# A change to a kernel

A Trainium2 kernel in raw Bass. Each change is traced through the code before it is run; then its result is given, and at the end why.

## The kernel

This version passes the check below. Parts that the changes do not touch are left out, as marked.

~~~python
from contextlib import ExitStack
import concourse.bass as bass
from concourse import mybir
F32 = mybir.dt.float32
BF16 = mybir.dt.bfloat16
I32 = mybir.dt.int32
ALU = mybir.AluOpType
ACT = mybir.ActivationFunctionType
AX = mybir.AxisListType
N, E, D = 6250, 106250, 96
DE32 = 32
COPIES = (0, 64, 96)
PART_AT = (0, 64, 96)
P = 128
QT = 4
Q = QT * P
CT = 4 * QT
CHUNK = CT * P
PAIRS = -(-E // (2 * CHUNK))
# ... lines 20 to 25 stand in the diff
NT = GT * GROUPS
# ... lines 27 to 34 stand in the diff
EPS = 1e-5
SLOPE = 0.01
PASSES = 6
EDGE32, EDGE17, PLAIN = "edge32", "edge17", "plain"
KIND = [EDGE32, EDGE32, EDGE17, PLAIN, PLAIN, PLAIN]
IS_MAX = [True, True, False, False, False, False]
HISTOGRAM = {0: "dst", 3: "src"}
def gnn_kernel(nc, x_nodes, x_t, src_t, dst_t, dst_now, dst_before, ea17_t, ea32_t, ea17_rows, ea32_rows,
               w_l0_msg1, w_l0_root1, w_l0_edge1, w_l0_msg2, w_l0_root2, w_l0_edge2,
               w_edge_in, b_edge_in, w_edge_out, w_self, w_neigh, w_l3, out):
    tables = [nc.dram_tensor(f"table{p}", [NP, D], F32).ap() for p in range(PASSES)]
    rows = nc.dram_tensor("scanned_rows", [EP + 1, D], F32).ap()
    keep_sum_d = nc.dram_tensor("keep_sum_d", [1, EP], BF16).ap()
    keep_max_d = nc.dram_tensor("keep_max_d", [1, EP], BF16).ap()
    ordered = nc.dram_tensor("ordered", [EP, ROW], F32).ap()
    ordered_ea = {EDGE32: nc.dram_tensor("ordered_ea32_t", [DE32, EP], F32).ap(),
                  EDGE17: nc.dram_tensor("ordered_ea17_t", [DE32, EP], F32).ap()}
# ... lines 52 to 58 stand in the diff
    bn_dim = nc.vector.BN_STATS_DIM
    ctx = ExitStack()
    with ctx:
        def sb(name, shape, dt=F32):
            return ctx.enter_context(nc.sbuf_tensor(name, shape, dt))
        def sem(name):
            return ctx.enter_context(nc.semaphore(name))
        src_ix = sb("src_ix", [P, 2, CT], I32)
        gath = sb("gath", [P, 2, CT, D])
        ea = sb("ea", [P, 2, CHUNK])
        parts = sb("parts", [P, 2, CHUNK], BF16)
        w_in = sb("w_in", [P, D])
        w_parts = [sb(f"w_parts{n}", [P, D], BF16) for n in range(3)]
# ... lines 72 to 78 stand in the diff
        x_sb = sb("x_sb", [P, NT, D])
        r_sb = sb("r_sb", [P, NT, D])
        agg = sb("agg", [P, 2, GT, D])
        node = sb("node", [P, 2, GT, D])
        node_t = sb("node_t", [D + 1, 2, GN])
        y = sb("y", [P, 2, GT, D])
        v = sb("v", [P, 2, GT, D])
        sq = sb("sq", [P, GT, D])
        moments = sb("moments", [P, GT, bn_dim])
        mean_var = sb("mean_var", [P, 2, GT, 2])
        rstd = sb("rstd", [P, GT])
        eps = sb("eps", [P, 1])
        dev = sb("dev", [P, 2, GT])
        end_ix = sb("end_ix", [P, 2, GT], I32)
        ends = sb("ends", [P, NT], I32)
        ids = sb("ids", [P, 2, TILES], I32)
        part = sb("part", [P, TILES], I32)
        lo = {k: sb(f"lo_{k}", [P, TILES], BF16) for k in ("dst", "src")}
        hi = {k: sb(f"hi_{k}", [P, TILES], BF16) for k in ("dst", "src")}
        flag = sb("flag", [P, TILES])
        keep_s = sb("keep_s", [P, TILES], BF16)
        keep_m = sb("keep_m", [P, TILES], BF16)
# ... lines 101 to 109 left out
        ident = sb("ident", [P, P])
        upper = sb("upper", [P, P])
        ones = sb("ones", [P, P])
        iota_i = sb("iota_i", [P, P], I32)
# ... lines 114 to 116 left out
        unordered = sb("unordered", [P, 1], I32)
        edge_row = sb("edge_row", [P, ROW])
        edge_col = sb("edge_col", [2 * DE32, P])
        dst_all = sb("dst_all", [P, P], I32)
# ... lines 121 to 129 left out
        to = sb("to", [P, 1], I32)
        minus_one = sb("minus_one", [1, 1], I32)
        W = {}
        FIRST_USED = ("msg1", "root1")
        loads = [("msg1", w_l0_msg1), ("root1", w_l0_root1), ("edge1", w_l0_edge1),
                 ("msg2", w_l0_msg2), ("root2", w_l0_root2), ("edge2", w_l0_edge2),
                 ("edge_in_b", b_edge_in), ("edge_out", w_edge_out),
                 ("self", w_self), ("neigh", w_neigh), ("l3", w_l3)]
        for name, ap in loads:
            W[name] = sb(f"w_{name}", list(ap.shape))
        banks = ctx.enter_context(nc.psum_tensor("banks", [P, 8, 512], F32))
        back_ps = [banks[:, b, 0:QT * D] for b in (0, 1)]
        w_ps = [banks[:, b, 0:QT * D] for b in (2, 3)]
        turn_ps = [banks[0:D, b, :] for b in (4, 5)]
# ... lines 144 to 147 left out
        one_lo_ps, edge_col_ps = banks[:, 2, 0:P], banks[0:2 * DE32, 2, 0:P]
        place_ps, count_ps = banks[:, 3, 0:NT], banks[:, 4, 0:NT]
        node_turn_ps = banks[0:D, 2:4, :].rearrange("p b c -> p (b c)")[:, 0:GN]
        y_ps = [banks[:, b, 0:GF] for b in (4, 5)]
        r_ps = [banks[:, b, 0:GF] for b in (6, 7)]
# ... lines 153 to 172 left out
        s_weights = sem("s_weights")
        s_more_weights = sem("s_more_weights")
        s_ids = sem("s_ids")
        s_seq = sem("s_seq")
        s_const = sem("s_const")
        s_split = sem("s_split")
# ... lines 179 to 184 stand in the diff
        s_gath = [sem(f"s_gath{k}") for k in range(8)]
        s_hid_ps = sem("s_hid_ps")
        s_hid = sem("s_hid")
        s_part = [sem(f"s_part{n}") for n in range(3)]
        s_rest = [sem(f"s_rest{n}") for n in range(2)]
        s_w_in = sem("s_w_in")
        s_w_parts = sem("s_w_parts")
        s_w = sem("s_w")
        s_msg = sem("s_msg")
        s_turn = sem("s_turn")
        s_scan = sem("s_scan")
        s_back = sem("s_back")
        s_evac = sem("s_evac")
        s_rows = [sem(f"s_rows{b}") for b in (0, 1)]
# ... lines 199 to 201 left out
        s_deg = sem("s_deg")
        s_prefix = sem("s_prefix")
        s_ends = sem("s_ends")
# ... lines 205 to 211 stand in the diff
        s_node = in_parts("s_node", 1, 2, 6)
        s_nturn = in_parts("s_nturn", 1, 2, 3, 6)
        s_nt = in_parts("s_nt", 1, 2, 3, 6)
        s_mm = in_parts("s_mm", 0, 1, 2, 3, 6)
        s_copied = in_parts("s_copied", 0, 1, 2, 3, 6)
        s_y = in_parts("s_y", 0, 1, 3, 4, 5, 6)
# ... lines 218 to 223 stand in the diff
                pair(i, False, False)
            pair(PAIRS - 1, False, True)
        def over_groups(eng, *stages):
            def step(i, b, known):
                for stage, lag in stages:
                    g = 2 * i + b - lag if known else None
                    if not known or 0 <= g < GROUPS:
                        stage(i + (b - lag) // 2, (b - lag) % 2, known and g < 2)
            for s in range(4):
                step(s // 2, s % 2, True)
            with eng.Fori(2, GPAIRS) as i:
                step(i, 0, False)
                step(i, 1, False)
            for s in range(GROUPS, GROUPS + max(lag for _, lag in stages)):
                step(s // 2, s % 2, True)
        def under(i, k, n):
            return type(i) is int and 8 * i + k < n
        def of_group(table, i, b):
            return table[:, bass.ds((2 * i + b) * GT, GT), :]
        def spread(table, i, b):
            return table[:, bass.ds((2 * i + b) * GT, GT)].unsqueeze(2).to_broadcast([P, GT, D])
# ... lines 245 to 264 stand in the diff
                with sp.Fori(0, TILES) as t:
                    sp.wait_ge(o_tile, t + 1)
                    sp.sem_inc(s_passed, 1)
                    tile = bass.ds(P * t, P)
                    sp.dma_start(edge_row[:, 0:DE32], ea32_rows[tile, :]).then_inc(o_load, 16)
                    sp.dma_start(edge_row[:, DE32:2 * DE32], ea17_rows[tile, :]).then_inc(o_load, 16)
                    sp.dma_start(dst_all[:, :], dst_seq[0:1, tile].to_broadcast([P, P])).then_inc(o_load, 16)
                sp.wait_ge(o_tile, TILES + 1)
                sp.dma_start(ordered_dst[0:1].unsqueeze(0), minus_one[:, :]).then_inc(o_out, 16)
                with sp.Fori(0, TILES) as t:
# ... lines 275 to 278 left out
                    tile = bass.ds(P * t, P)
# ... lines 280 to 282 left out
                    sp.dma_start(ordered_ea[EDGE32][:, tile], edge_col[0:DE32, :]).then_inc(o_out, 16)
                    sp.dma_start(ordered_ea[EDGE17][:, tile], edge_col[DE32:2 * DE32, :]).then_inc(o_out, 16)
                    sp.dma_start(ordered_dst[bass.ds(P * t + 1, P)].unsqueeze(1),
                                 edge_row[:, DST_AT:DST_AT + 1].bitcast(I32)).then_inc(o_out, 16)
                sp.wait_ge(o_ids, TILES + 1)
                sp.dma_start(ordered_src, ids[:, 1, :]).then_inc(o_out, 16)
                sp.wait_ge(o_out, 16 + 48 * TILES + 16)
                sp.dma_start(part[:, :], ordered_dst[1:1 + EP].rearrange("(p n) -> p n", p=P)).then_inc(s_seq, 16)
                sp.dma_start(flag[:, :].bitcast(I32), ordered_dst[0:EP].rearrange("(p n) -> p n", p=P)).then_inc(s_seq, 16)
            def load_edges(to, given, ordered_here, done):
                sp.sem_inc(s_passed, 1)
                with sp.If(out_of_order > 0):
                    sp.dma_start(to, ordered_here).then_inc(done, 16)
                with sp.Else():
                    sp.dma_start(to, given).then_inc(done, 16)
# ... lines 298 to 301 left out
            for p in range(PASSES):
                edge_src = {EDGE32: ea32_t, EDGE17: ea17_t}.get(KIND[p])
                keep_d = keep_max_d if IS_MAX[p] else keep_sum_d
# ... lines 305 to 324 stand in the diff
                        sp.dma_start(keep[:, b, :], keep_d[0:1, at].to_broadcast([D, CHUNK])).then_inc(s_keep[b], 16)
                over_pairs(sp, loads_of_pair)
                n = p + 1
                if p == 0:
                    over_groups(sp, (store_y(n, tables_v[1]), 0))
                elif p == 1:
                    def store_node(i, b, first):
                        sp.wait_ge(s_node[n], 2 * i + b + 1)
                        sp.dma_start(of_group(tables_v[2], i, b), node[:, b, :, :]).then_inc(s_table[n][b], 16)
                    over_groups(sp, (store_node, 0))
                elif p < 5:
                    def store_r(i, b, first):
                        sp.wait_ge(s_y[n], 2 * i + b + 1)
                        sp.dma_start(of_group(tables_v[p + 1], i, b), of_group(r_sb, i, b)).then_inc(s_table[n][b], 16)
                    over_groups(sp, (store_r, 0))
                else:
                    over_groups(sp, (store_y(n, out_v), 0))
            for b in (0, 1):
                sp.wait_ge(s_table[PASSES][b], 16 * GPAIRS)
        @block.gpsimd
        def _(pool):
            pool.memset(ident[:, :], 1.0)
# ... lines 347 to 349 left out
            pool.iota(iota_i[:, :], [[1, P]], base=0, channel_multiplier=0).then_inc(s_const, 1)
            pool.drain()
            pool.tensor_copy(iota_b[:, :], iota_i[:, :]).then_inc(s_const, 1)
            pool.affine_select(out=ident[:, :], in_=ident[:, :], compare_op=ALU.is_equal, fill=0.0, base=0,
                               pattern=[[-1, P]], channel_multiplier=1).then_inc(s_const, 1)
            pool.affine_select(out=upper[:, :], in_=upper[:, :], compare_op=ALU.is_ge, fill=0.0, base=0,
# ... lines 356 to 358 left out
            with pool.If(out_of_order > 0):
# ... lines 360 to 362 left out
                with pool.Fori(0, TILES) as t:
                    pool.wait_ge(o_to, t + 1)
                    pool.sem_inc(s_passed, 1)
                    pool.indirect_dma_start(ordered[:, :], bass.IndirectOffsetOnAxis(ap=to[:, 0:1], axis=0),
# ... lines 367 to 369 left out
            for p in range(PASSES):
                for b in (0, 1):
                    pool.wait_ge(s_table[p][b], 16 * GPAIRS)
                def gather_pair(i, first, last):
                    for b in (0, 1):
                        pool.wait_ge(s_ix[b], 16 * (PAIRS * p + i + 1))
                        for k in range(4):
                            if not first:
                                q = QUARTERS * p + 8 * i + 4 * b + k - 7
                                pool.wait_ge(s_turn if KIND[p] == PLAIN else s_msg, q)
                            pool.sem_inc(s_passed, 1)
                            for t in range(QT * k, QT * k + QT):
                                pool.indirect_dma_start(
                                    gath[:, b, t, :], None, tables[p][:, :],
                                    bass.IndirectOffsetOnAxis(ap=src_ix[:, b, t:t + 1], axis=0),
                                ).then_inc(s_gath[4 * b + k], 16)
# ... lines 386 to 392 stand in the diff
                    if not first:
                        pool.wait_ge({2: s_nturn, 5: s_node}.get(p, s_agg_used)[n], 2 * i + b - 1)
                    pool.tensor_copy(end_ix[:, b, :], ends[:, bass.ds((2 * i + b) * GT, GT)]).then_inc(s_end_ix[n], 1)
                    pool.wait_ge(s_end_ix[n], 2 * i + b + 1)
                    pool.sem_inc(s_passed, 1)
                    for t in range(GT):
                        pool.indirect_dma_start(
                            agg[:, b, t, :], None, rows[:, :],
                            bass.IndirectOffsetOnAxis(ap=end_ix[:, b, t:t + 1], axis=0),
                        ).then_inc(s_agg[n][b], 16)
                over_groups(pool, (gather_ends, 0))
        @block.tensor
# ... lines 405 to 434 stand in the diff
                pe.wait_ge(s_copied[0], GROUPS)
                with pe.Fori(0, QUARTERS) as q:
                    pe.wait_ge(o_hot, q + 1)
                    for t in range(QT):
                        m = pe.matmul(hist_ps, hot_lo[:, 0, t, :], hot_hi[:, 0, t, :], start=t == 0, stop=t == QT - 1)
# ... lines 440 to 443 left out
                with pe.Fori(0, TILES) as t:
                    pe.wait_ge(o_one, t + 1)
                    pe.transpose(one_lo_ps, one_lo[:, :], ident[:, :]).then_inc(o_turn, 1)
                    pe.matmul(count_ps, one_lo[:, :], one_hi[:, :], start=True, stop=True)
                    pe.wait_ge(o_turned, t + 1)
                    pe.matmul(place_ps, one_lo_t[:, :], place[:, :], start=True, stop=True).then_inc(o_found, 1)
                with pe.Fori(0, TILES) as t:
# ... lines 451 to 456 stand in the diff
                if p < 3:
                    pe.wait_ge(s_copied[p], GROUPS)
                def hidden(i, k):
                    b, at = k // 4, k % 4 * Q
                    if at == 0:
                        pe.wait_ge(s_part[2], 2 * i + b + 1)
                    if not under(i, k, 2):
                        pe.wait_ge(s_hid, 8 * i + k - 1)
                    for n in range(3):
                        m = pe.matmul(hid_ps[k % 2], w_parts[n][:, :], parts[:, b, at:at + Q],
                                      start=n == 0, stop=n == 2)
                    m.then_inc(s_hid_ps, 1)
                def edge_rows(i, k):
                    b, at = k // 4, k % 4 * Q
                    if not under(i, k, 2):
                        pe.wait_ge(s_msg, base + 8 * i + k - 1)
                    if KIND[p] == EDGE17:
                        pe.wait_ge(s_hid, 8 * i + k + 1)
                    elif at == 0:
                        pe.wait_ge(s_ea[b], 16 * (PAIRS * p + i + 1))
                    for t in range(QT):
                        if KIND[p] == EDGE17:
                            lhs, w = hid[:, k % 2, t * P:(t + 1) * P], W["edge_out"]
                        else:
                            lhs, w = ea[0:DE32, b, at + t * P:at + (t + 1) * P], W["edge1" if p == 0 else "edge2"]
                        m = pe.matmul(w_ps[k % 2][:, t * D:(t + 1) * D], lhs, w[:, :], start=True, stop=True)
                    m.then_inc(s_w, 1)
                def turn(i, k):
                    if KIND[p] == PLAIN:
                        pe.wait_ge(s_gath[k], 16 * QT * (PAIRS * p + i + 1))
                    else:
                        pe.wait_ge(s_msg, base + 8 * i + k + 1)
                    if not under(i, k, 2):
                        pe.wait_ge(s_scan, base + 8 * i + k - 1)
                    for t in range(QT):
                        if KIND[p] == PLAIN:
                            rows_in = gath[:, k // 4, QT * (k % 4) + t, :]
                        else:
                            rows_in = msg[:, k % 2, t * D:(t + 1) * D]
                        m = pe.transpose(turn_ps[k % 2][:, t * P:(t + 1) * P], rows_in, ident[:, :])
                    m.then_inc(s_turn, 1)
                def turn_back(i, k, first):
                    if first and k < LAG:
# ... lines 500 to 512 stand in the diff
                    if p not in HISTOGRAM or (first and k < 2):
                        return
                    h = k % 2
                    pe.wait_ge(s_hot, hist_base + 8 * i + k - 1)
                    for t in range(QT):
                        m = pe.matmul(hist_ps, hot_lo[:, h, t, :], hot_hi[:, h, t, :],
                                      start=first and k == 2 and t == 0, stop=last and k == 1 and t == QT - 1,
                                      skip_group_check=True)
                    m.then_inc(s_hist, 1)
                if KIND[p] == EDGE17:
# ... lines 523 to 525 left out
                if KIND[p] != PLAIN:
                    edge_rows(0, 0)
                def pair(i, first, last):
                    for k in range(8):
                        if KIND[p] == EDGE17 and not (last and k > 5):
                            hidden(i + (k + 2) // 8, (k + 2) % 8)
                        if KIND[p] != PLAIN and not (last and k == 7):
# ... lines 533 to 537 left out
                for k in range(LAG):
                    if k < 2:
                        count(PAIRS, k, False, True)
                    turn_back(PAIRS, k, False)
# ... lines 542 to 547 left out
                def turn_nodes(i, b, first):
                    if p == 2:
                        pe.wait_ge(s_agg[n][b], 16 * GT * (i + 1))
                    else:
                        pe.wait_ge(s_node[n], 2 * i + b + 1)
                    if not (first and b == 0):
                        pe.wait_ge(s_nt[n], 2 * i + b)
                    for t in range(GT):
# ... lines 556 to 589 stand in the diff
            with act.If(out_of_order > 0):
                with act.Fori(0, TILES) as t:
                    act.wait_ge(o_turn, t + 1)
                    act.activation(one_lo_t[:, :], one_lo_ps, ACT.Copy).then_inc(o_turned, 1)
                with act.Fori(0, TILES) as t:
                    act.wait_ge(o_col_ps, t + 1)
                    act.activation(edge_col[:, :], edge_col_ps, ACT.Copy).then_inc(o_col, 1)
            act.wait_ge(s_const, 5)
            act.dma_start(rows[EP:EP + 1, :], zero_row[:, :]).then_inc(s_rows[1], 16)
            for p in range(PASSES):
                base = QUARTERS * p
                def hidden_relu(i, k):
                    act.wait_ge(s_hid_ps, 8 * i + k + 1)
                    if not under(i, k, 2):
                        act.wait_ge(s_w, base + 8 * i + k - 1)
                    act.activation(hid[0:D, k % 2, :], hid_ps[k % 2], ACT.Relu, bias=W["edge_in_b"][:, 0:1])\
                       .then_inc(s_hid, 1)
                def evacuate(i, k, first):
                    if first and k < LAG:
                        return
                    g8 = (k - LAG) % 8
# ... lines 611 to 623 stand in the diff
                        act.wait_ge(s_ea[b], 16 * (2 * PAIRS + len(COPIES) * (i + 1)))
                    else:
                        act.wait_ge(s_rest[n - 1], 2 * i + b + 1)
                    if n == 0 and not (type(i) is int and i == 0):
                        act.wait_ge(s_hid_ps, 8 * i + 4 * b - 4)
                    act.activation(parts[rows_in, b, :], ea[rows_in, b, :], ACT.Copy).then_inc(s_part[n], 1)
                if KIND[p] == EDGE17:
# ... lines 631 to 636 stand in the diff
                    for k in range(8):
# ... lines 638 to 644 stand in the diff
                for k in range(LAG):
                    evacuate(PAIRS, k, False)
                n = p + 1
                if p == 0:
                    act.wait_ge(s_deg, 2)
                    act.activation(roots[:, :, :], norms[:, :, :], ACT.Sqrt).then_inc(s_roots, 1)
# ... lines 651 to 670 stand in the diff
                    act.wait_ge(s_var[n], 2 * i + b + 1)
                    act.activation(dev[:, b, :], mean_var[:, b, :, 1], ACT.Sqrt, bias=eps[:, 0:1]).then_inc(s_dev[n], 1)
                stages = {0: [(take_turned, 0), (leave, 1)],
                          1: [(deviation, 0), (take_turned, 1), (leave, 2)],
                          2: [(take_turned, 0), (deviation, 1)],
                          4: [(deviation, 0)],
                          5: [(take_turned, 0), (deviation, 1)]}.get(p)
                if stages:
                    over_groups(act, *stages)
        @block.vector
        def _(ve):
            ve.memset(eps[:, :], EPS)
            ve.memset(w_in[DE32:COPIES[1], :], 0.0)
            ve.memset(hid[D:D + 1, :, :], 1.0)
            ve.memset(node_t[D:D + 1, :, :], 1.0).then_inc(s_const, 1)
            ve.wait_ge(s_seq, 32)
            ve.tensor_tensor(keep_s[:, :], part[:, :], flag[:, :].bitcast(I32), ALU.is_lt)
            ve.drain()
# ... lines 689 to 696 stand in the diff
                ve.tensor_copy(hi[k][:, :], tile_ids)
                ve.tensor_copy(lo[k][:, :], place_ids)
                ve.drain()
            def quarter_hots(side, h, q):
                at = bass.ds(q * QT, QT)
                ve.tensor_tensor(hot_lo[:, h, :, :], lo[side][:, at].unsqueeze(2).to_broadcast([P, QT, P]),
                                 iota_b[:, :].unsqueeze(1).to_broadcast([P, QT, P]), ALU.is_equal)
                return ve.tensor_tensor(hot_hi[:, h, :, :], hi[side][:, at].unsqueeze(2).to_broadcast([P, QT, NT]),
                                        iota_b[:, 0:NT].unsqueeze(1).to_broadcast([P, QT, NT]), ALU.is_equal)
# ... lines 706 to 717 left out
            with ve.If(out_of_order > 0):
# ... lines 719 to 721 left out
                with ve.Fori(0, QUARTERS) as q:
# ... lines 723 to 731 left out
                with ve.Fori(0, TILES) as t:
                    ve.wait_ge(o_load, 48 * t + 48)
                    for n, at in ((0, DST_AT), (1, SRC_AT)):
                        ve.tensor_copy(edge_row[:, at:at + 1].bitcast(I32), ids[:, n, bass.ds(t, 1)])
                    ve.tensor_scalar(one_lo[:, :], iota_b[:, :], lo["dst"][:, bass.ds(t, 1)], None, ALU.is_equal)
                    ve.tensor_scalar(one_hi[:, :], iota_b[:, 0:NT], hi["dst"][:, bass.ds(t, 1)], None, ALU.is_equal)\
# ... lines 738 to 751 left out
                    ve.tensor_tensor(to[:, :], found[:, :], rank[:, :], ALU.add).then_inc(o_to, 1)
                ve.sem_inc(o_ids, 1)
                with ve.Fori(0, TILES) as t:
                    ve.wait_ge(o_row, 16 * t + 16)
                    ve.tensor_copy(ids[:, 0, bass.ds(t, 1)], edge_row[:, DST_AT:DST_AT + 1].bitcast(I32))
                    ve.tensor_copy(ids[:, 1, bass.ds(t, 1)], edge_row[:, SRC_AT:SRC_AT + 1].bitcast(I32)).then_inc(o_ids, 1)
# ... lines 758 to 768 left out
            ve.wait_ge(s_w_in, 16 * len(COPIES))
            for n in range(3):
                ve.drain()
                ve.tensor_copy(w_parts[n][:, :], w_in[:, :])
                ve.drain()
                if n < 2:
                    ve.tensor_tensor(w_in[:, :], w_in[:, :], w_parts[n][:, :], ALU.subtract)
            ve.memset(parts[DE32:COPIES[1], :, :], 0.0)
            ve.memset(ea[DE32:COPIES[1], :, :], 0.0).then_inc(s_w_parts, 1)
            ve.wait_ge(s_const, 5)
            ve.drain()
            for p in range(PASSES):
                base = QUARTERS * p
                keep_op, take_op = (ALU.min, ALU.max) if IS_MAX[p] else (ALU.mult, ALU.add)
                def message(i, k):
                    ve.wait_ge(s_w, base + 8 * i + k + 1)
                    ve.wait_ge(s_gath[k], 16 * QT * (PAIRS * p + i + 1))
                    if not under(i, k, 2):
                        ve.wait_ge(s_turn, base + 8 * i + k - 1)
                    ve.tensor_tensor(msg[:, k % 2, :], w_ps[k % 2],
                                     gath[:, k // 4, QT * (k % 4):QT * (k % 4) + QT, :].rearrange("p t f -> p (t f)"),
                                     ALU.add if KIND[p] == EDGE32 else ALU.mult).then_inc(s_msg, 1)
                def leave_rest(i, b, n):
                    rows_in = slice(PART_AT[n + 1], P)
                    ve.wait_ge(s_part[n], 2 * i + b + 1)
                    ve.tensor_tensor(ea[rows_in, b, :], ea[rows_in, b, :], parts[rows_in, b, :], ALU.subtract)\
                      .then_inc(s_rest[n], 1)
                def scan_quarter(i, k, first):
                    b, at = k // 4, k % 4 * Q
                    if at == 0:
                        ve.wait_ge(s_keep[b], 16 * (PAIRS * p + i + 1))
                        if not first:
                            ve.wait_ge(s_back, base + 8 * i + k - 4)
                    if first and k == 0:
# ... lines 803 to 811 stand in the diff
                    if p not in HISTOGRAM:
                        return
                    side = HISTOGRAM[p]
                    h = k % 2
                    if not (first and k < 2):
                        ve.wait_ge(s_hist, hist_base + 8 * i + k - 1)
                    quarter_hots(side, h, 8 * i + k).then_inc(s_hot, 1)
                if KIND[p] == EDGE17:
# ... lines 820 to 825 stand in the diff
                    for k in range(8):
                        if KIND[p] != PLAIN and not (last and k == 7):
# ... lines 828 to 834 stand in the diff
                over_pairs(ve, pair)
                if p == 0:
                    ve.wait_ge(s_hist, QUARTERS)
# ... lines 838 to 844 left out
                    ve.scalar_tensor_tensor(below[:, :], below[:, :], -1.0 - EP, has[:, :], ALU.add, ALU.mult)
                    ve.drain()
                    ve.tensor_scalar(ends[:, :], below[:, :], float(EP), None, ALU.add).then_inc(s_ends, 1)
# ... lines 848 to 851 left out
                elif p == 3:
                    ve.wait_ge(s_hist, 2 * QUARTERS)
# ... lines 854 to 860 left out
                if p < 3:
                    ve.wait_ge(s_copied[p], GROUPS)
                def statistics(b):
                    ve.drain()
                    for t in range(GT):
                        ve.bn_stats(moments[:, t, :], v[:, b, t, :])
                    ve.drain()
                    for t in range(GT):
                        last = ve.bn_aggr(mean_var[:, b, t, :], moments[:, t, :])
                    last.then_inc(s_var[n], 1)
                def add_and_rectify(i, b, first):
                    ve.drain()
                    ve.wait_ge(s_agg[n][b], 16 * GT * (i + 1))
                    ve.tensor_tensor(v[:, b, :, :], agg[:, b, :, :], of_group(r_sb, i, b), ALU.add)\
# ... lines 875 to 886 left out
                def dense_sum(i, b, first):
                    products_in = y_ps[b].rearrange("p (t f) -> p t f", f=D)
                    ve.drain()
                    ve.wait_ge(s_mm[n], 2 * i + b + 1)
                    if p == 2:
                        ve.tensor_tensor(v[:, b, :, :], products_in, of_group(r_sb, i, b), ALU.add)\
                          .then_inc(s_copied[n], 1)
                        ve.drain()
                        ve.scalar_tensor_tensor(v[:, b, :, :], v[:, b, :, :], 0.0, of_group(x_sb, i, b), ALU.max, ALU.add)
                    else:
                        ve.tensor_tensor(v[:, b, :, :], products_in, of_group(x_sb, i, b), ALU.add)\
                          .then_inc(s_copied[n], 1)
                    statistics(b)
                def hop(i, b, first):
                    ve.drain()
                    ve.wait_ge(s_agg[n][b], 16 * GT * (i + 1))
# ... lines 903 to 905 left out
                    if p == 3:
                        ve.tensor_tensor(of_group(r_sb, i, b), v[:, b, :, :], spread(dis2, i, b), ALU.mult)\
                          .then_inc(s_y[n], 1)
# ... lines 909 to 913 left out
                def scale_in(i, b, first):
                    ve.wait_ge(s_agg[n][b], 16 * GT * (i + 1))
# ... lines 916 to 919 left out
                def normalise(i, b, first):
# ... lines 921 to 924 left out
                    def scaled(to):
                        for t in range(GT):
                            last = ve.tensor_scalar(to(t), v[:, b, t, :], mean_var[:, b, t, 0:1], rstd[:, t:t + 1],
                                                    ALU.subtract, ALU.mult)
                        return last
                    if p == 1:
                        if not first:
                            ve.wait_ge(s_nturn[n], 2 * i + b - 1)
                            ve.wait_ge(s_copied[n], 2 * i + b - 1)
                            ve.wait_ge(s_table[n][b], 16 * i)
                        scaled(lambda t: node[:, b, t, :]).then_inc(s_node[n], 1)
                    elif p == 5:
                        if not first:
                            ve.wait_ge(s_table[n][b], 16 * i)
                        scaled(lambda t: y[:, b, t, :]).then_inc(s_y[n], 1)
                    else:
                        scaled(lambda t: x_sb[:, bass.ds((2 * i + b) * GT + t, 1), :].rearrange("p a f -> p (a f)"))
                        ve.drain()
                        ve.tensor_tensor(of_group(r_sb, i, b), of_group(x_sb, i, b),
                                         spread(dis if p == 2 else outn, i, b), ALU.mult).then_inc(s_y[n], 1)
# ... lines 945 to 962 left out
    before = np.concatenate([np.full((1,), -1, dst.dtype), dst[:-1]])
# ... lines 964 to 986 left out
~~~

## The check

Each version is built for the chip and then run in the instruction-level simulator with its race detector on. The run must end, and the outputs must be finite and agree with the reference within bounds. A version can fail by a data race, a semaphore race, a deadlock, NaN or inf, wrong values, a read of memory that it has not written, or a refusal by the build. The simulator fills memory that was never written with NaN and refuses most reads of bytes that still belong to an earlier tile.

## Change 1, to the kernel above

~~~diff
--- before.py
+++ after.py
@@ -20,6 +20,7 @@
 EP = PAIRS * 2 * CHUNK
 TILES = EP // P
 QUARTERS = 8 * PAIRS
+STORES = (PAIRS, PAIRS + 3)
 GT = 5
 GROUPS = 10
 GPAIRS = GROUPS // 2
@@ -27,8 +28,8 @@
 NP = NT * P
 GN = GT * P
 GF = GT * D
-SPLIT_AT = {3: (1, 0, 0), 4: (1, 0, 1), 5: (1, 0, 2), 7: (1, 1, 0), 0: (0, 1, 1), 1: (0, 1, 2)}
-LAG = 5
+SPLIT_AT = {2: (1, 0, 0), 3: (1, 0, 1), 4: (1, 0, 2), 6: (1, 1, 0), 7: (1, 1, 1), 0: (0, 1, 2)}
+LAG = 2
 ROW = 2 * DE32 + 2
 SRC_AT, DST_AT = 2 * DE32, 2 * DE32 + 1
 BIG = 3.3895313892515355e38
@@ -52,7 +53,7 @@
     ordered_src = nc.dram_tensor("ordered_src_t", [P, TILES], I32).ap()
     ordered_dst = nc.dram_tensor("ordered_dst", [1 + EP], I32).ap()
     dst_seq = dst_now.rearrange("p n -> (p n)").unsqueeze(0)
-    rows_v = rows[0:EP, :].rearrange("(c p j) f -> p c (j f)", p=P, j=CT)
+    rows_v = rows[0:EP, :].rearrange("(q p j) f -> p q (j f)", p=P, j=QT)
     tables_v = [t.rearrange("(t p) f -> p t f", p=P) for t in tables]
     x_v = x_nodes.rearrange("(t p) f -> p t f", p=P)
     out_v = out.rearrange("(t p) f -> p t f", p=P)
@@ -72,7 +73,7 @@
         keep = sb("keep", [D, 2, CHUNK], BF16)
         msg = sb("msg", [P, 2, QT * D])
         hid = sb("hid", [D + 1, 2, Q])
-        scan = sb("scan", [D, 2, CHUNK])
+        scan = sb("scan", [D + 1, 2, CHUNK])
         back = sb("back", [P, 2, CT * D])
         hot_lo = sb("hot_lo", [P, 2, QT, P], BF16)
         hot_hi = sb("hot_hi", [P, 2, QT, NT], BF16)
@@ -179,6 +180,8 @@
         s_keep_made = sem("s_keep_made")
         s_keep_out = sem("s_keep_out")
         s_x = sem("s_x")
+        s_ones_row = sem("s_ones_row")
+        s_x_t = [sem(f"s_x_t{n}") for n in range(GPAIRS)]
         s_ix = [sem(f"s_ix{b}") for b in (0, 1)]
         s_ea = [sem(f"s_ea{b}") for b in (0, 1)]
         s_keep = [sem(f"s_keep{b}") for b in (0, 1)]
@@ -205,7 +208,6 @@
         s_roots = sem("s_roots")
         def in_parts(name, *which):
             return {n: sem(f"{name}_{n}") for n in which}
-        s_nt_in = [sem(f"s_nt_in{b}") for b in (0, 1)]
         s_end_ix = in_parts("s_end_ix", 1, 2, 3, 4, 5, 6)
         s_agg = {n: [sem(f"s_agg{b}_{n}") for b in (0, 1)] for n in (1, 2, 3, 4, 5, 6)}
         s_agg_used = in_parts("s_agg_used", 1, 2, 4, 5)
@@ -218,6 +220,9 @@
         s_var = in_parts("s_var", 2, 3, 5, 6)
         s_dev = in_parts("s_dev", 2, 3, 5, 6)
         s_table = {n: [sem(f"s_table{b}_{n}") for b in (0, 1)] for n in range(PASSES + 1)}
+        def x_columns(g, groups=1, k=D):
+            to, at = (scan, g) if g < 6 else (back, g - 6)
+            return to[0:k, :, :].rearrange("p b e -> p (b e)")[:, at * GN:(at + groups) * GN]
         def over_pairs(eng, pair):
             pair(0, True, False)
             with eng.Fori(1, PAIRS - 1) as i:
@@ -245,20 +250,18 @@
         block = ctx.enter_context(nc.Block())
         @block.sync
         def _(sp):
-            for name, ap in loads:
-                sp.dma_start(W[name][:, :], ap).then_inc(s_weights if name in FIRST_USED else s_more_weights, 16)
-            def load_x_t(i, b, first):
-                if not first:
-                    sp.wait_ge(s_mm[0], 2 * i + b - 1)
-                sp.dma_start(node_t[0:D, b, :], x_t[:, bass.ds((2 * i + b) * GN, GN)]).then_inc(s_nt_in[b], 16)
+            sp.dma_start(W["msg1"][:, :], w_l0_msg1).then_inc(s_weights, 16)
+            for n in range(GPAIRS):
+                sp.dma_start(x_columns(2 * n, 2), x_t[:, 2 * n * GN:2 * (n + 1) * GN]).then_inc(s_x_t[n], 16)
+            sp.dma_start(W["root1"][:, :], w_l0_root1).then_inc(s_weights, 16)
             def store_y(n, table):
                 def group(i, b, first):
                     sp.wait_ge(s_y[n], 2 * i + b + 1)
                     sp.dma_start(of_group(table, i, b), y[:, b, :, :]).then_inc(s_table[n][b], 16)
                 return group
-            for to in COPIES:
-                sp.dma_start(w_in[to:to + DE32, :], w_edge_in).then_inc(s_w_in, 16)
-            over_groups(sp, (load_x_t, 0), (store_y(0, tables_v[0]), 1))
+            for g in range(GROUPS):
+                sp.wait_ge(s_y[0], g + 1)
+                sp.dma_start(of_group(tables_v[0], 0, g), of_group(r_sb, 0, g)).then_inc(s_table[0][g % 2], 16)
             sp.wait_ge(s_order, 1)
             out_of_order = sp.value_load(unordered[0:1, 0:1], min_val=0, max_val=1)
             with sp.If(out_of_order > 0):
@@ -305,20 +308,20 @@
                 def loads_of_pair(i, first, last):
                     for b in (0, 1):
                         q = 8 * i + 4 * b
+                        at = bass.ds(CHUNK * (2 * i + b), CHUNK)
+                        if edge_src is not None:
+                            if not first:
+                                if KIND[p] == EDGE17:
+                                    sp.wait_ge(s_part[2], 2 * i + b - 1)
+                                else:
+                                    sp.wait_ge(s_w, QUARTERS * p + q - 4)
+                            for to in (COPIES if KIND[p] == EDGE17 else (0,)):
+                                load_edges(ea[to:to + DE32, b, :], edge_src[:, at], ordered_ea[KIND[p]][:, at], s_ea[b])
                         if not first:
                             for k in range(4):
                                 sp.wait_ge(s_gath[4 * b + k], 16 * QT * (PAIRS * p + i))
                         tiles = bass.ds(CT * (2 * i + b), CT)
                         load_edges(src_ix[:, b, :], src_t[:, tiles], ordered_src[:, tiles], s_ix[b])
-                        at = bass.ds(CHUNK * (2 * i + b), CHUNK)
-                        if edge_src is not None:
-                            if not first:
-                                if KIND[p] == EDGE17:
-                                    sp.wait_ge(s_hid_ps, q - 4)
-                                else:
-                                    sp.wait_ge(s_w, QUARTERS * p + q - 4)
-                            for to in (COPIES if KIND[p] == EDGE17 else (0,)):
-                                load_edges(ea[to:to + DE32, b, :], edge_src[:, at], ordered_ea[KIND[p]][:, at], s_ea[b])
                         if not first:
                             sp.wait_ge(s_scan, QUARTERS * p + q - 4)
                             sp.sem_inc(s_passed, 1)
@@ -386,7 +389,7 @@
                 over_pairs(pool, gather_pair)
                 n = p + 1
                 for b in (0, 1):
-                    pool.wait_ge(s_rows[b], 16 * (PAIRS * (p + 1) + b))
+                    pool.wait_ge(s_rows[b], 16 * (STORES[b] * (p + 1) + b))
                 if p == 0:
                     pool.wait_ge(s_ends, 1)
                 def gather_ends(i, b, first):
@@ -405,30 +408,25 @@
         def _(pe):
             pe.wait_ge(s_const, 5)
             pe.wait_ge(s_weights, 16 * len(FIRST_USED))
-            def products(done, b, weights):
-                for to, w in zip((y_ps[b], r_ps[b]), weights):
-                    if w is None:
-                        continue
-                    k = W[w].shape[0]
-                    for t in range(GT):
-                        m = pe.matmul(to[:, t * D:(t + 1) * D], node_t[0:k, b, t * P:(t + 1) * P], W[w][:, :],
-                                      start=True, stop=True)
+            def products(done, to, columns, w):
+                for t in range(GT):
+                    m = pe.matmul(to[:, t * D:(t + 1) * D], columns[:, t * P:(t + 1) * P], W[w][0:columns.shape[0], :],
+                                  start=True, stop=True)
                 m.then_inc(done, 1)
-            def project_x(i, b, first):
-                pe.wait_ge(s_nt_in[b], 16 * (i + 1))
-                if not first:
-                    pe.wait_ge(s_y[0], 2 * i + b - 1)
-                products(s_mm[0], b, ("msg1", None))
-            def root_x(i, b, first):
-                pe.wait_ge(s_nt_in[b], 16 * (i + 1 + GPAIRS))
-                if not first:
-                    pe.wait_ge(s_copied[0], 2 * i + b - 1)
-                products(s_mm[0], b, (None, "root1"))
             pe.wait_ge(s_falls, 1)
             pe.matmul(falls_ps, ones[:, :], falls[:, :], start=True, stop=True).then_inc(s_falls_sum, 1)
-            over_groups(pe, (project_x, 0))
+            for g in range(GROUPS):
+                if g % 2 == 0:
+                    pe.wait_ge(s_x_t[g // 2], 16)
+                if g >= 2:
+                    pe.wait_ge(s_y[0], g - 1)
+                products(s_mm[0], y_ps[g % 2], x_columns(g), "msg1")
             pe.wait_ge(s_order, 1)
-            over_groups(pe, (root_x, 0))
+            pe.wait_ge(s_ones_row, 1)
+            for g in range(GROUPS):
+                if g >= 2:
+                    pe.wait_ge(s_copied[0], g - 1)
+                products(s_mm[0], r_ps[g % 2], x_columns(g, k=D + 1), "root1")
             out_of_order = pe.value_load(unordered[0:1, 0:1], min_val=0, max_val=1)
             with pe.If(out_of_order > 0):
                 pe.wait_ge(s_y[0], GROUPS)
@@ -451,6 +449,8 @@
                     pe.wait_ge(o_row, 16 * t + 16)
                     pe.sem_inc(s_passed, 1)
                     pe.transpose(edge_col_ps, edge_row[:, 0:2 * DE32], ident[:, :]).then_inc(o_col_ps, 1)
+            def columns_of(w, b):
+                return node_t[0:W[w].shape[0], b, :]
             pe.wait_ge(s_more_weights, 16 * (len(loads) - len(FIRST_USED)))
             for p in range(PASSES):
                 base = QUARTERS * p
@@ -500,13 +500,12 @@
                         return
                     g8 = (k - LAG) % 8
                     b, g = g8 // 4, g8 % 4
-                    if g == 0:
-                        pe.wait_ge(s_scan, base + 8 * i + k - LAG + 4)
+                    pe.wait_ge(s_scan, base + 8 * i + k - LAG + 1)
                     if not (first and k < LAG + 2):
                         pe.wait_ge(s_evac, base + 8 * i + k - LAG - 1)
                     for t in range(QT):
                         m = pe.transpose(back_ps[g8 % 2][:, t * D:(t + 1) * D],
-                                         scan[:, b, QT * g + t:CHUNK:CT], ident[0:D, 0:D])
+                                         scan[0:D, b, Q * g + t:Q * (g + 1):QT], ident[0:D, 0:D])
                     m.then_inc(s_back, 1)
                 hist_base = QUARTERS * (p // 3)
                 def count(i, k, first, last):
@@ -556,34 +555,38 @@
                         m = pe.transpose(node_turn_ps[:, t * P:(t + 1) * P],
                                          agg[:, b, t, :] if p == 2 else node[:, b, t, :], ident[:, :])
                     m.then_inc(s_nturn[n], 1)
-                weights = {0: ("msg2", "root2"), 1: (None, "self"), 2: ("neigh", None), 5: ("l3", None)}.get(p)
+                y_weight = {0: "msg2", 2: "neigh", 5: "l3"}.get(p)
+                r_weight = {0: "root2", 1: "self"}.get(p)
                 def multiply(i, b, first):
                     pe.wait_ge(s_nt[n], 2 * i + b + 1)
                     if not first:
                         pe.wait_ge(s_copied[n], 2 * i + b - 1)
-                    products(s_mm[n], b, weights)
-                if weights:
+                    if y_weight:
+                        products(s_mm[n], y_ps[b], columns_of(y_weight, b), y_weight)
+                    if r_weight:
+                        products(s_mm[n], r_ps[b], columns_of(r_weight, b), r_weight)
+                if y_weight or r_weight:
                     over_groups(pe, (turn_nodes, 0), (multiply, 1))
         @block.scalar
         def _(act):
             act.dma_start(part[:, :], dst_now).then_inc(s_seq, 16)
             act.dma_start(flag[:, :].bitcast(I32), dst_before).then_inc(s_seq, 16)
+            for g in range(GROUPS):
+                act.wait_ge(s_mm[0], g + 1)
+                act.activation(of_group(r_sb, 0, g), y_ps[g % 2].rearrange("p (t f) -> p t f", f=D), ACT.Copy)\
+                   .then_inc(s_y[0], 1)
+            for name, ap in loads:
+                if name not in FIRST_USED:
+                    act.dma_start(W[name][:, :], ap).then_inc(s_more_weights, 16)
             act.dma_start(ids[:, 0, :], dst_t).then_inc(s_ids, 16)
             act.dma_start(ids[:, 1, :], src_t).then_inc(s_ids, 16)
-            def leave_x(i, b, first):
-                if not first:
-                    act.wait_ge(s_table[0][b], 16 * i)
-                act.wait_ge(s_mm[0], 2 * i + b + 1)
-                act.activation(y[:, b, :, :], y_ps[b].rearrange("p (t f) -> p t f", f=D), ACT.Copy).then_inc(s_y[0], 1)
-            def load_x_t_again(i, b, first):
-                act.wait_ge(s_mm[0], GROUPS + 2 * i + b - 1)
-                act.dma_start(node_t[0:D, b, :], x_t[:, bass.ds((2 * i + b) * GN, GN)]).then_inc(s_nt_in[b], 16)
-            def leave_root(i, b, first):
-                act.wait_ge(s_mm[0], GROUPS + 2 * i + b + 1)
-                act.activation(of_group(r_sb, i, b), r_ps[b].rearrange("p (t f) -> p t f", f=D), ACT.Copy)\
+            for to in COPIES:
+                act.dma_start(w_in[to:to + DE32, :], w_edge_in).then_inc(s_w_in, 16)
+            for g in range(GROUPS):
+                act.wait_ge(s_table[0][g % 2], 16 * (g // 2 + 1))
+                act.wait_ge(s_mm[0], GROUPS + g + 1)
+                act.activation(of_group(r_sb, 0, g), r_ps[g % 2].rearrange("p (t f) -> p t f", f=D), ACT.Copy)\
                    .then_inc(s_copied[0], 1)
-            over_groups(act, (leave_x, 0))
-            over_groups(act, (load_x_t_again, 0), (leave_root, 1))
             act.dma_start(x_sb[:, :, :], x_v).then_inc(s_x, 16)
             act.wait_ge(s_order, 1)
             out_of_order = act.value_load(unordered[0:1, 0:1], min_val=0, max_val=1)
@@ -611,13 +614,16 @@
                     b, g = g8 // 4, g8 % 4
                     turn_i = i if k >= LAG else i - 1
                     if g == 0 and not (p == 0 and first):
-                        act.wait_ge(s_rows[b], 16 * (PAIRS * p + turn_i + b))
+                        act.wait_ge(s_rows[b], 16 * (STORES[b] * p + turn_i + b))
                     act.wait_ge(s_back, base + 8 * i + k - LAG + 1)
                     act.activation(back[:, b, g * QT * D:(g + 1) * QT * D], back_ps[g8 % 2], ACT.Copy).then_inc(s_evac, 1)
-                    if g == 3:
+                    last_chunk = type(turn_i) is int and 2 * turn_i + b == 2 * PAIRS - 1
+                    if g == 3 or last_chunk:
+                        n = 1 if last_chunk else 4
                         act.wait_ge(s_evac, base + 8 * i + k - LAG + 1)
-                        act.dma_start(rows_v[:, bass.ds(2 * turn_i + b, 1), :].rearrange("p c x -> p (c x)"),
-                                      back[:, b, :]).then_inc(s_rows[b], 16)
+                        act.dma_start(rows_v[:, bass.ds(8 * turn_i + g8 - n + 1, n), :],
+                                      back[:, b, (g - n + 1) * QT * D:(g + 1) * QT * D]
+                                      .rearrange("p (q x) -> p q x", q=n)).then_inc(s_rows[b], 16)
                 def take_part(i, b, n):
                     rows_in = slice(PART_AT[n], P)
                     if n == 0:
@@ -631,6 +637,7 @@
                     for n in range(3):
                         take_part(0, 0, n)
                     take_part(0, 1, 0)
+                    take_part(0, 1, 1)
                     hidden_relu(0, 0)
                     hidden_relu(0, 1)
                 def pair(i, first, last):
@@ -638,7 +645,7 @@
                         if KIND[p] == EDGE17 and not (last and k > 5):
                             hidden_relu(i + (k + 2) // 8, (k + 2) % 8)
                         evacuate(i, k, first)
-                        if KIND[p] == EDGE17 and k in SPLIT_AT and not (last and k > 1):
+                        if KIND[p] == EDGE17 and k in SPLIT_AT and not (last and k > 0):
                             turn, b, n = SPLIT_AT[k]
                             take_part(i + turn, b, n)
                 over_pairs(act, pair)
@@ -651,20 +658,22 @@
                 if p == 3:
                     act.wait_ge(s_deg, 3)
                     act.activation(roots[:, 0, :], outn[:, :], ACT.Sqrt).then_inc(s_roots, 1)
+                each = 2 if p == 0 else 1
                 def take_turned(i, b, first):
                     act.wait_ge(s_nturn[n], 2 * i + b + 1)
                     if not first:
-                        act.wait_ge(s_mm[n], 2 * i + b - 1)
+                        act.wait_ge(s_mm[n], each * (2 * i + b - 1))
                     act.activation(node_t[0:D, b, :], node_turn_ps, ACT.Copy).then_inc(s_nt[n], 1)
                 def leave(i, b, first):
                     if p == 1:
                         act.activation(of_group(x_sb, i, b), node[:, b, :, :], ACT.Copy)
-                    act.wait_ge(s_mm[n], 2 * i + b + 1)
                     if p == 0:
+                        act.wait_ge(s_mm[n], 2 * (2 * i + b) + 1)
                         if not first:
                             act.wait_ge(s_table[n][b], 16 * i)
                         act.activation(y[:, b, :, :], y_ps[b].rearrange("p (t f) -> p t f", f=D), ACT.Copy)\
                            .then_inc(s_y[n], 1)
+                    act.wait_ge(s_mm[n], each * (2 * i + b + 1))
                     act.activation(of_group(r_sb, i, b), r_ps[b].rearrange("p (t f) -> p t f", f=D), ACT.Copy)\
                        .then_inc(s_copied[n], 1)
                 def deviation(i, b, first):
@@ -689,8 +698,11 @@
             ve.tensor_reduce(falls[:, :], keep_s[:, :], AX.X, ALU.max).then_inc(s_falls, 1)
             ve.wait_ge(s_falls_sum, 1)
             ve.tensor_scalar(unordered[:, :], falls_ps, 0.5, None, ALU.is_gt).then_inc(s_order, 1)
+            ve.memset(scan[D:D + 1, :, :], 1.0)
+            ve.memset(back[D:D + 1, :, :], 1.0).then_inc(s_ones_row, 1)
             def split_ids(n, k):
-                tile_ids, place_ids = (back[:, b, 0:TILES].bitcast(I32) for b in (0, 1))
+                tile_ids, place_ids = (x[:, :, :, :].rearrange("p b t f -> p (b t f)")[:, 0:TILES].bitcast(I32)
+                                       for x in (v, node))
                 ve.tensor_scalar(tile_ids, ids[:, n, :], 7, None, ALU.arith_shift_right)
                 ve.tensor_scalar(place_ids, ids[:, n, :], P - 1, None, ALU.bitwise_and)
                 ve.drain()
@@ -803,9 +815,9 @@
                         start = 0.0
                     else:
                         ve.wait_ge(s_scan, base + 8 * i + k)
-                        start = scan[:, b, at - 1:at] if at else scan[:, 1 - b, CHUNK - 1:CHUNK]
+                        start = scan[0:D, b, at - 1:at] if at else scan[0:D, 1 - b, CHUNK - 1:CHUNK]
                     ve.wait_ge(s_turn, base + 8 * i + k + 1)
-                    ve.tensor_tensor_scan(scan[:, b, at:at + Q], keep[:, b, at:at + Q], turn_ps[k % 2],
+                    ve.tensor_tensor_scan(scan[0:D, b, at:at + Q], keep[:, b, at:at + Q], turn_ps[k % 2],
                                           start, keep_op, take_op).then_inc(s_scan, 1)
                 hist_base = QUARTERS * (p // 3)
                 def one_hots(i, k, first):
@@ -820,6 +832,7 @@
                     leave_rest(0, 0, 0)
                     leave_rest(0, 0, 1)
                     leave_rest(0, 1, 0)
+                    leave_rest(0, 1, 1)
                 if KIND[p] != PLAIN:
                     message(0, 0)
                 def pair(i, first, last):
@@ -828,7 +841,7 @@
                             message(i + (k + 1) // 8, (k + 1) % 8)
                         scan_quarter(i, k, first)
                         one_hots(i, k, first)
-                        if KIND[p] == EDGE17 and k in SPLIT_AT and not (last and k > 1):
+                        if KIND[p] == EDGE17 and k in SPLIT_AT and not (last and k > 0):
                             turn, b, n = SPLIT_AT[k]
                             if n < 2:
                                 leave_rest(i + turn, b, n)
~~~

### Trace

1. Inventory, in diff order.
- Constants: `STORES` = (26, 29), since PAIRS = ceil(106250/4096) = 26. `SPLIT_AT` is rearranged and `LAG` goes from 5 to 2.
- `rows_v` is cut into 512-row quarters. `scan` gains row 96.
- Semaphores: `s_ones_row` and five `s_x_t` come in; the two `s_nt_in` go.
- `x_columns` is a view of `scan` and `back`.
- SP prologue: x loads go into `scan`/`back`, and ten stores run from `r_sb` to table 0 on `s_table[0][g % 2]`.
- SP pair loop: the `ea` loads move first and wait on `s_part[2]`.
- Pool: the `s_rows` totals use `STORES`.
- PE: new `products`, prologue loops over banks 4-7, `turn_back` per quarter, and two `s_mm` increments per group at p = 0.
- ACT: prologue copies into `r_sb`, weight loads, quarter stores of the last chunk, split schedule, `leave`.
- VE: ones rows, `split_ids` scratch in `v`/`node`, `scan[0:D]`, split schedule.

2. `x_columns` bounds. The flattened `scan` has 4096 columns; g = 0, 2, 4 with two groups end at 6*640 = 3840. `back` has 2*1536 = 3072; g = 6, 8 end at 4*640 = 2560. The loads write rows 0:96 and the memsets write row 96, so they are disjoint. PE waits for `s_x_t[g // 2]` before msg1 and for `s_ones_row` before the 97-row root1 product. The increment sits on the second memset, which follows the first in VE's strict FIFO. The shapes of msg1 and root1 are not printed; nothing printed contradicts 96 and 97 rows.

3. When do `scan` and `back` get overwritten? VE's first scan waits for `s_turn`, which comes from a PE transpose issued after every root product. The Trainium skill's tensor-engine page says matmuls complete in program order. ACT writes `back` only after `s_back`, later still on PE. `split_ids` no longer touches `back`: it needs 832 columns, and `v` and `node` have 2*5*96 = 960 each. This closes.

4. Row order. `scan[0:D, b, Q * g + t:Q * (g + 1):QT]` puts column 512g + t + 4p on partition p, slot t. `rows_v` puts row 512q + 4p + j there. Each slice has 128 columns, so the two agree.

5. `LAG` = 2. `turn_back(i,k)` handles quarter 8i+k-2 and waits for `s_scan` = base+8i+k-1. `turn(i,k)` already needs that same count, so no cycle arises there. The `back_ps` bank is free once `s_evac` reaches base+8i+k-3, which is what the line asks for. At the end, k = 0 and 1 with i = 26 give quarters 206 and 207. All 208 are covered, and `count` for k < 2 still runs.

6. Stores. For b = 0 there are 26 per pass. For b = 1 there are 25 full ones plus four of one quarter, which is 29. For the last chunk, g8 = 4..7 with n = 1 gives quarter 200+g8 and the `back` slice at g*384. The wait at its g = 0 is 16*(29p+25+1): 25 stores of this pass plus the zero-row write. The four last stores share `s_rows[1]`, but only their total is waited for afterwards, by Pool and by the next pass. Sound.

7. Split schedule, p = 2. Order for pair i: k=0 (i,1,2); k=2,3,4 (i+1,0,0..2); k=6,7 (i+1,1,0..1). The prologue supplies (0,0,0..2) and (0,1,0..1). PE needs `s_part[2]` for (i,1) at k = 2, and ACT gives it at k = 0. PE needs (i+1,0) at k = 6, and ACT gives it at k = 4 after VE's subtract at k = 3. `take_part(i+1,1,0)` needs `s_hid_ps` = 8i+8, issued at PE k = 5. The last pair keeps only k = 0, giving (25,1,2). No cycle.

8. `ea` reuse. SP waits for `s_part[2]` >= 2i+b-1, the last read of that buffer by `take_part` n = 2. The earlier subtracts precede it through `s_rest`. For pair i+1, b = 1, SP first passes the b = 0 keep wait, `s_scan` of 8i+4, reached at VE k = 3 and ahead of ACT's need at k = 6. Closes.

9. `s_mm` at p = 0. Two increments per group; `leave` waits for 2(2i+b)+1 and then 2(2i+b+1), and `take_turned` multiplies by `each`. `multiply` waits for `s_copied`, which follows the y copy on ACT. Closes.

10. Prologue PSUM. PE writes `y_ps[g % 2]` after `s_y[0]` >= g-1, so group g-2 has been copied. `r_ps` likewise uses `s_copied[0]`. `s_more_weights` gets nine loads, matching 11-2. No cycle: `s_order` depends on ACT's first two loads, which precede its waits.

11. Prologue stores of `r_sb`. SP runs, for g = 0..9, `sp.wait_ge(s_y[0], g + 1)` and then a store with `.then_inc(s_table[0][g % 2], 16)`. What holds back the store of g = 2 until that of g = 0 lands? `s_y[0]` comes from ACT, whose copy waits only for `s_mm[0]`; PE's product waits only for `s_y[0]` and `s_x_t`. No line in this chain waits for `s_table`. Each copy has its own slice of `r_sb`, so five stores can be in flight on each semaphore.

12. ACT then overwrites `r_sb` with root results after `act.wait_ge(s_table[0][g % 2], 16 * (g // 2 + 1))`. For g = 0 this is 16 out of an eventual 80, and the stores of g = 0, 2, 4, 6, 8 can all contribute to it. The Trainium skill's DMA page says a DMA's 16 increments come from independently finishing engines, that two DMAs in flight on one semaphore can satisfy such a wait before the first has landed, and that completion is not FIFO per issuing engine. So 16 may be 10 from g = 0 and 6 from g = 2, while g = 0's bytes are still being read.

13. Does another wait cover it? `act.wait_ge(s_mm[0], GROUPS + g + 1)` comes from root1 on PE, gated by `s_order`, `s_ones_row` and `s_copied[0]`; none follows a table store. The removed `leave_x` waited for `s_table[0][b]` >= 16*i before making the next `y[b]`, so at most one store per semaphore was outstanding. That throttle went with it. The later `store_r` also lets stores pile up, but only its total of 80 is waited for. Here 16, 32, 48 and 64 are partial counts, and only g = 8 and 9 wait for the full 80.

14. Weighing. Layout, counts, split schedule and buffer lifetimes close. The partial waits on `s_table[0]` stand: different increments can meet them, and the `r_sb` overwrite depends on them. This lies in the prologue, before any pass. The values might well come out right in a timed run, since ACT issues many DMAs before the first wait, but a race detector judging order should object. The forecast is a semaphore race, reported at ACT's wait on `s_table[0][0]`; the data race on `r_sb` is its consequence.

Verdict before the run: it fails with a semaphore race (chance of passing: 17 in 100).

### Result

The version failed with a semaphore race.

~~~text
SemaphoreRace: Activation (I-7961) waits for semaphore $230 s_table0_0 >= 16, which can be met by SP (I-60) (incremented it to 16) and also by SP (I-76) (incremented it to 80): on hardware the wait may pass after either.
~~~

## Trying a fix

Step 12 found this fault. ACT's wait for 16 on `s_table0_0` is the `g` = 0 one; I-60 is the first even store, I-76 the fifth. The repair must make every count waited for complete, and 16 * `GPAIRS` = 80 does that without throttling the stores.

~~~diff
--- before.py
+++ after.py
@@ -584,5 +584,5 @@
                 act.dma_start(w_in[to:to + DE32, :], w_edge_in).then_inc(s_w_in, 16)
             for g in range(GROUPS):
-                act.wait_ge(s_table[0][g % 2], 16 * (g // 2 + 1))
+                act.wait_ge(s_table[0][g % 2], 16 * GPAIRS)
                 act.wait_ge(s_mm[0], GROUPS + g + 1)
                 act.activation(of_group(r_sb, 0, g), r_ps[g % 2].rearrange("p (t f) -> p t f", f=D), ACT.Copy)\
~~~

Only all five stores on a semaphore can make 80, so no other increment can stand in, and each `r_sb` slice is read before ACT overwrites it. No cycle appears: the stores need only `s_y[0]` up to 10, which ACT's earlier copies give before this wait. Pool already waits for the same total. The remaining risk is a second fault hidden behind the first, in the quarter stores, the `LAG` of 2 or the split schedule, whose counts appear to close. Chance of passing: 83 in 100.

The patched version passed the check.

The pass confirms that full totals on `s_table[0]` remove the race, and it showed no second fault in the rest of the change; the patched version was not run on a chip. The patch cures the fault. It gives up the overlap of the early root copies with the later table stores of their parity. One semaphore per store, each waited for at 16, would keep that overlap; that form was not run.

## Why change 1 failed

A wait on a DMA semaphore identifies landed data only when no increment outside those it is meant to count can help to reach the count. An outside increment is harmless when it is ordered after the wait or after the counted increments. The Trainium skill's DMA page shows the danger for transfers in flight together. Before the change, `leave_x` waited for `16 * i` before the next copy into `y`, so at most one store per semaphore was in flight. By that rule a chip could overwrite `r_sb` mid-read and store wrong rows; this was not run.

The trace in hindsight. Steps 11 to 13 decided it: unthrottled stores, partial waits of 16 to 64, and the loss of the `leave_x` throttle. One clause of step 13 is false: for `g` >= 2 the root product's wait on `s_copied[0]` does follow ACT's wait on `s_table[0]` for group `g` - 2. That earlier wait is itself for a partial count, so it does not show which store has landed, and for `g` = 0 there is no such wait at all. The data race on `r_sb` in step 14 is a consequence that the message does not report. The patched version keeps the shared buffer and removes that race by order alone, as every root copy now follows all the stores of its parity. Since that version keeps the rest of the change, its pass supports the closings of steps 2 to 10 in the simulator. Step 2 left the `msg1` and `root1` weight shapes open as unprinted; the verdict did not rest on them.

To carry over. When a change gives each group its own staging slice and so drops the wait that kept one store in flight per semaphore, recheck every partial-count wait on that semaphore. While the stores share it and nothing orders the later ones after the wait or after the earlier increments, of the waits on that semaphore only one for the full total identifies what has landed.
